# A change to a kernel

A Trainium2 kernel in raw Bass. Each change is traced through the code before it is run; then its result is given, and at the end why.

## The inputs

From the reference program:

~~~python
kernel_name = 'mk_flamingo_gated_d4_seqx_r4_7f4ec8'
~~~

The reference program's inputs, by name, type and shape:

~~~text
x: float32 [4, 512, 256]
ctx_1024: float32 [4, 1601, 256]
mask_Bx1x1xS2_if1: int32 [4, 1, 1, 1601]
g_xattn: float32 [4]
g_ffn: float32 [4]
L0_xattn_Wq: float32 [256, 256]
L0_xattn_bq: float32 [256]
L0_xattn_Wk: float32 [256, 256]
L0_xattn_bk: float32 [256]
L0_xattn_Wv: float32 [256, 256]
L0_xattn_bv: float32 [256]
L0_xattn_Wo: float32 [256, 256]
L0_xattn_bo: float32 [256]
L0_ffn_weight: float32 [256, 256]
L1_xattn_Wq: float32 [256, 256]
L1_xattn_bq: float32 [256]
L1_xattn_Wk: float32 [256, 256]
L1_xattn_bk: float32 [256]
L1_xattn_Wv: float32 [256, 256]
L1_xattn_bv: float32 [256]
L1_xattn_Wo: float32 [256, 256]
L1_xattn_bo: float32 [256]
L1_ffn_gate_w: float32 [8, 256]
L1_ffn_w1: float32 [8, 256, 1024]
L1_ffn_b1: float32 [8, 1024]
L1_ffn_w2: float32 [8, 1024, 256]
L1_ffn_b2: float32 [8, 256]
L2_xattn_Wq: float32 [256, 256]
L2_xattn_bq: float32 [256]
L2_xattn_Wk: float32 [256, 256]
L2_xattn_bk: float32 [256]
L2_xattn_Wv: float32 [256, 256]
L2_xattn_bv: float32 [256]
L2_xattn_Wo: float32 [256, 256]
L2_xattn_bo: float32 [256]
L2_ffn_wg: float32 [256, 8]
L2_ffn_w1: float32 [8, 256, 1024]
L2_ffn_b1: float32 [8, 1024]
L2_ffn_w2: float32 [8, 1024, 256]
L2_ffn_b2: float32 [8, 256]
L3_xattn_Wq: float32 [256, 256]
L3_xattn_bq: float32 [256]
L3_xattn_Wk: float32 [256, 256]
L3_xattn_bk: float32 [256]
L3_xattn_Wv: float32 [256, 256]
L3_xattn_bv: float32 [256]
L3_xattn_Wo: float32 [256, 256]
L3_xattn_bo: float32 [256]
L3_ffn_gate_wi: float32 [256, 1024]
L3_ffn_gate_bi: float32 [1024]
L3_ffn_gate_wo: float32 [1024, 256]
L3_ffn_gate_bo: float32 [256]
L3_ffn_exp_wi: float32 [8, 256, 1024]
L3_ffn_exp_bi: float32 [8, 1024]
L3_ffn_exp_wo: float32 [8, 1024, 256]
L3_ffn_exp_bo: float32 [8, 256]
~~~

## The kernel

This version passes the check below. Parts that the changes do not touch are left out, as marked.

~~~python
from contextlib import ExitStack
from dataclasses import dataclass
import numpy as np
import concourse.bass as bass
import concourse.mybir as mybir
F32, BF16, I32 = mybir.dt.float32, mybir.dt.bfloat16, mybir.dt.int32
U32 = mybir.dt.uint32
ALU, ACT, AX = mybir.AluOpType, mybir.ActivationFunctionType, mybir.AxisListType
B, T, D, S2 = 4, 512, 256, 1601
N = B * T
H, HD = 16, 16
NE, FF = 8, 1024
# ... lines 13 to 15 left out
DC = D // P
# ... lines 17 to 19 left out
MOST = N // P + NE - 1
XTILES = MOST + 3
EPS = 1e-5
CHUNKS = [(c, min(512, S2 - c)) for c in range(0, S2, 512)]
DMA = 16
class Signal:
    def __init__(self, kn, name, step):
        self.sem = kn.ctx.enter_context(kn.nc.semaphore(name))
        self.step, self.base = step, 0
    def at(self, n):
        return self.base + n * self.step
# ... lines 31 to 37 left out
    def sbuf(self, ctx, name, shape, dt=F32):
        self.n_names += 1
        return ctx.enter_context(self.nc.sbuf_tensor(f"{name}_{self.n_names}", shape, dt))
    def psum(self, ctx, name, shape, dt=F32):
        self.n_names += 1
        return ctx.enter_context(self.nc.psum_tensor(f"{name}_{self.n_names}", shape, dt))
    def sema(self, name, step=1):
        if name not in self.semas:
            self.semas[name] = Signal(self, name, step)
        return self.semas[name]
# ... lines 48 to 53 left out
    def fence(self, *ends):
        nc = self.nc
        for sem, value in ends:
            for eng in (nc.tensor, nc.scalar, nc.vector, nc.gpsimd, nc.sync):
                eng.wait_ge(sem, value)
RUNS = ((0, 0, 3), (3, 1, 2), (5, 2, 1))
def store_parts(eng, kind, to, src, sem):
    rows, _, n = src.shape
    for slot, part, many in RUNS:
        of = src[:, 0:many, :] if kind == "k" else src[:, part:part + 1, :].to_broadcast([rows, many, n])
# ... lines 64 to 70 left out
def norm_stats_dve(kn, of, stats, i, lo=0, hi=NT):
# ... lines 72 to 78 left out
def norm_pool(kn, of, lo=0, hi=NT, nth=0):
# ... lines 80 to 83 left out
def norm_dve(kn, of, xn, lo=0, hi=NT, nth=0):
    dve, (_, n_pow, n_x, n_turned, n_kept) = kn.nc.vector, norm_signals(kn, of)
# ... lines 86 to 93 left out
def norm_pe(kn, of, slots, xn, lo=0, hi=NT):
    pe, (_, _, n_x, n_turned, n_kept) = kn.nc.tensor, norm_signals(kn, of)
# ... lines 96 to 104 left out
def norm_act(kn, of, slots, lo=0, hi=NT):
    act, (_, _, _, n_turned, n_kept) = kn.nc.scalar, norm_signals(kn, of)
# ... lines 107 to 111 left out
def norm_close(kn, of, parts=1):
# ... lines 113 to 115 left out
    RING = 4
    def __init__(self, kn, sb, w, slots, order, in_parts, rope, plan):
        self.w, self.slots, self.in_parts, self.rope = w, slots, in_parts, rope
        self.wk, self.wv, self.bk = sb("p_wk", [P, DC, D]), sb("p_wv", [P, DC, D]), sb("p_bk", [P, DC])
        self.at, self.kf = sb("p_ctx", [P, 4, DC, 512]), sb("p_kf", [P, self.RING, 512])
        self.vb = sb("p_vb", [P, 2, 4, D])
# ... lines 122 to 126 left out
        self.chunks, self.splits, s, k = [], dict(pool=0, dve=0), 0, 0
        self.all_slots, self.copied = rope is not None, ()
        self.stores = [0] * self.RING
        self.swaps = [0] * self.RING
        self.parts = []
        for count, engines in plan:
# ... lines 133 to 161 left out
    def keys_of(self, part):
        return [x for c in self.parts[part] for x in c["keys"]]
def prepare_weights_sp(kn, p):
    sp, p_w = kn.nc.sync, kn.sema("p_w", DMA)
    sp.dma_start(p.wk[:], p.w["wk"].rearrange("(c p) n -> p c n", p=P)).then_inc(p_w.sem, DMA)
    sp.dma_start(p.bk[:], p.w["bk"]).then_inc(p_w.sem, DMA)
    sp.dma_start(p.wv[:], p.w["wv"].rearrange("(c p) n -> p c n", p=P)).then_inc(p_w.sem, DMA)
    prepare_load_sp(kn, p, 3)
    if p.rope is not None:
        p_rope = kn.sema("p_rope", DMA)
        sp.dma_start(p.turn[:], p.rope).then_inc(p_rope.sem, DMA)
def prepare_load_sp(kn, p, upto):
    sp, p_full = kn.nc.sync, kn.sema("p_full")
# ... lines 175 to 183 left out
    split, kept = kn.sema("p_split_" + x["by"]), kn.sema(f"p_k{x['k'] % p.RING}", DMA)
# ... lines 185 to 191 left out
def prepare_sp(kn, p, part, leave=0):
    held, chunks = [], p.parts[part]
    for c in chunks:
        if not leave or c["i"] + leave // DC <= chunks[-1]["i"]:
            prepare_load_sp(kn, p, min(c["i"] + 4, len(p.chunks)))
        if c["b"] in p.in_parts:
            for x in c["keys"]:
                held.append(x)
                if len(held) > max(2, leave):
                    prepare_store_sp(kn, p, held.pop(0))
    if leave:
        return held
    for x in held:
        prepare_store_sp(kn, p, x)
def copy_slots(kn, b, j, sem):
    rows = kn.dram["kready"][b, P * j:P * j + P, :, :]
# ... lines 208 to 210 left out
    sp, copied = kn.nc.sync, kn.sema("p_copied", DMA)
    stored = len([x for c in p.chunks if c["end"] <= p.ended(part) for x in c["keys"]])
    for f in range(p.RING):
        kept = kn.sema(f"p_k{f}", DMA)
# ... lines 215 to 220 left out
def prepare_pe(kn, p, part):
    pe, p_full, p_free, p_w = kn.nc.tensor, kn.sema("p_full"), kn.sema("p_free"), kn.sema("p_w", DMA)
    many = len(p.slots)
    pe.wait_ge(p_w.sem, p_w.at(3))
    for c in p.parts[part]:
        f, (c0, n) = c["i"] % 4, CHUNKS[c["n_c"]]
        arrived = kn.sema(f"p_ctx{f}", DMA)
        pe.wait_ge(arrived.sem, arrived.at(c["i"] // 4 + 1))
        for x in c["keys"]:
            j, s = x["j"], x["s"]
            if s >= many:
                pe.wait_ge(p_free.sem, p_free.at(s - many + 1))
            for kc in range(DC):
                m = pe.matmul(p.slots[s % many][:, 0:n], p.wk[:, kc, P * j:P * j + P], p.at[:, f, kc, 0:n],
                              start=kc == 0, stop=kc == DC - 1)
            m.then_inc(p_full.sem, 1)
        for t, s in c["values"]:
            if s >= many:
                pe.wait_ge(p_free.sem, p_free.at(s - many + 1))
            k0 = P * t - c0
            for kc in range(DC):
                m = pe.matmul(p.slots[s % many][0:KW[t], 0:D], p.at[:, f, kc, k0:k0 + KW[t]], p.wv[:, kc, :],
                              start=kc == 0, stop=kc == DC - 1)
            m.then_inc(p_full.sem, 1)
def prepare_act(kn, p, part):
    act, p_full, p_free, p_w = kn.nc.scalar, kn.sema("p_full"), kn.sema("p_free"), kn.sema("p_w", DMA)
    values = kn.dram["values"]
    many = len(p.slots)
    act.wait_ge(p_w.sem, p_w.at(3))
    for c in p.parts[part]:
        c0, n = CHUNKS[c["n_c"]]
        for x in c["keys"]:
            j, s, k = x["j"], x["s"], x["k"]
            f, slot = k % p.RING, p.slots[s % many]
            kept = kn.sema(f"p_k{f}", DMA)
            act.wait_ge(p_full.sem, p_full.at(s + 1))
            if k >= p.RING:
                act.wait_ge(kept.sem, kept.at(x["stored"]))
            i = act.activation(p.kf[:, f, 0:n], slot[:, 0:n], ACT.Identity, bias=p.bk[:, j:j + 1])
            if x["by"] and p.rope is None:
                i = act.activation(p.ks[:, f, 0, 0:n], slot[:, 0:n], ACT.Identity, bias=p.bk[:, j:j + 1])
            i.then_inc(p_free.sem, 1)
            if x["by"] and p.rope is not None:
                swapped = kn.sema(f"p_sw{f}", DMA)
                act.wait_ge(p_free.sem, p_free.at(s + 1))
                for r in (0, P // 2):
                    act.dma_start(p.kr[r:r + P // 2, f, 0:n], p.kf[P // 2 - r:P - r, f, 0:n]).then_inc(swapped.sem, DMA)
            if not x["by"]:
                act.wait_ge(p_free.sem, p_free.at(s + 1))
                act.dma_start(kn.dram["keys"][c["b"], P * j:P * j + P, c0:c0 + n], p.kf[:, f, 0:n]).then_inc(kept.sem, DMA)
        f = c["i"] % 2
        kept = kn.sema(f"p_v{f}", DMA)
        if c["i"] >= 2:
            act.wait_ge(kept.sem, kept.at(c["i"] // 2))
        for i, (t, s) in enumerate(c["values"]):
            act.wait_ge(p_full.sem, p_full.at(s + 1))
            act.copy(p.vb[0:KW[t], f, i, :], p.slots[s % many][0:KW[t], 0:D]).then_inc(p_free.sem, 1)
        h, t0 = KW[t], c["values"][0][0]
        act.wait_ge(p_free.sem, p_free.at(s + 1))
        act.dma_start(values[c["b"], 0:h, t0:t + 1, :], p.vb[0:h, f, 0:t + 1 - t0, :]).then_inc(kept.sem, DMA)
def prepare_split(kn, p, pieces, eng, name):
    if not pieces:
        return
    own = name + "_own"
    p_free, done = kn.sema("p_free"), kn.sema("p_split_" + name)
    for x in pieces:
        if x["by"] != name:
            continue
        f, c0, n = x["k"] % p.RING, x["c0"], x["cols"]
        src = o = p.kf[:, f, 0:n]
        eng.wait_ge(p_free.sem, p_free.at(x["s"] + 1))
        if p.rope is not None:
            swapped, p_rope = kn.sema(f"p_sw{f}", DMA), kn.sema("p_rope", DMA)
            o = p.kr[:, f, 0:n]
            eng.wait_ge(p_rope.sem, p_rope.at(1))
            eng.wait_ge(swapped.sem, swapped.at(2 * x["swap"]))
            eng.tensor_tensor(src, src, p.turn[:, 0, c0:c0 + n], ALU.mult)
            kn.settle(eng, own, eng.tensor_tensor(o, o, p.turn[:, 1, c0:c0 + n], ALU.mult))
            kn.settle(eng, own, eng.tensor_tensor(src, src, o, ALU.add))
        split3(kn, eng, own, kn.cst["ones"][:, 0:1].to_broadcast([P, n]), o, src, [p.ks[:, f, k, 0:n] for k in range(3)],
               p.rope is None).then_inc(done.sem, 1)
def prepare_close(kn, p):
    n = len(p.chunks)
    for name, k in (("p_full", p.n), ("p_free", p.n), ("p_split_pool", p.splits["pool"]), ("p_split_dve", p.splits["dve"])):
        if p.in_parts or "split" not in name:
            kn.sema(name).close(k)
    kn.sema("p_w", DMA).close(3)
    if p.rope is not None:
        kn.sema("p_rope", DMA).close(1)
    for f in range(4):
        kn.sema(f"p_ctx{f}", DMA).close(n // 4)
    names = []
    for k in range(p.RING):
        kn.sema(f"p_k{k}", DMA).close(p.stores[k])
        names.append(f"p_k{k}")
        if p.rope is not None:
            kn.sema(f"p_sw{k}", DMA).close(2 * p.swaps[k])
    if p.copied:
        kn.sema("p_copied", DMA).close(2 * DC * len(p.copied))
        names.append("p_copied")
    for k in range(2):
        kn.sema(f"p_v{k}", DMA).close(n // 2)
        names.append(f"p_v{k}")
    return [(kn.sema(n).sem, kn.sema(n).base) for n in names]
# ... lines 325 to 332 left out
PIECE = 400
# ... lines 334 to 339 stand in the diff
    kind: str
# ... lines 341 to 352 left out
class Plan:
    def __init__(self, rope, mask, ready):
        self.rope, self.mask, self.ready = rope, mask, ready
# ... lines 356 to 359 left out
    def next(self, name, by=1):
        n = self.count.get(name, 0)
        self.count[name] = n + by
# ... lines 363 to 369 stand in the diff
                u.s = self.next("s", 2 if self.rope else 1)
            u.n = self.next("split_" + u.by)
            if kind == "k" and self.ready:
                u.at = self.next(f"kl{u.f}")
            u.before = self.set_of.get(u.f)
            self.set_of[u.f] = u
        elif kind in ("v", "s2"):
            u.s = self.next("s")
        elif kind in ("max", "turn", "sum", "norm", "out", "bias"):
            u.m = self.next("m")
        if kind in ("pv", "turn", "sum", "norm", "take", "peak"):
            u.n = self.next(kind)
        self.units.append(u)
        return u
# ... lines 384 to 406 left out
    def split(self, kind, b, c, n_c, engines):
        n = self.next("split")
        self.add(kind, b=b, j=c, k=n_c, by=engines[n % len(engines)], f=n % (4 if n < 10 and not self.ready else 2))
# ... lines 410 to 440 left out
    def lay_out(self):
        lead, self.late = self.lead, []
# ... lines 443 to 454 left out
        for _ in self.project(0, ("dve",), "q"):
            pass
        self.add("fetch", b=0, g=0, what="q", k=NG, by="qd")
        for _ in keys:
            pass
        self.add("fetch", b=0, g=0, what="k", k=1, by="kd0")
        for kind in ("stats", "scale", "ln"):
# ... lines 462 to 466 left out
        for n, _ in enumerate(self.maxima(0, 0)):
            if n % 2:
                next(v, None)
        for _ in v:
# ... lines 471 to 492 left out
        for gen in (self.normalise(NG - 1, B - 1), self.output(B - 1)):
            for _ in gen:
                pass
    def lay_out_ready(self):
# ... lines 497 to 502 stand in the diff
        self.add("fetch", b=0, g=0, what="q", k=NG, by="qd")
# ... lines 504 to 511 stand in the diff
        peaks = (self.chain(self.maxima(1, 0), self.maxima(2, 0, 0, lead)), MAX_STEPS + lead, 0, JOBS - 1)
        last = ()
        for b in range(B):
            on = b + 1 < B
# ... lines 516 to 537 left out
    def find(self, kind, **f):
        for u in reversed(self.units):
# ... lines 540 to 546 stand in the diff
    with ctx:
        sb = lambda name, shape, dt=F32: kn.sbuf(ctx, name, shape, dt)
        a = HeadBuffers()
        a.w, a.gate, a.scale, a.rope, a.mask, a.plan, a.ready = w, gate, scale, rope, mask, plan, ready
        a.setup = setup
        a.key_loads = 3 if rope is not None else 1
        a.clears = ready and rope is None
# ... lines 554 to 573 left out
        a.e_t = sb("e_t", [P, 2, HG, T])
# ... lines 575 to 580 left out
        a.ot = sb("ot", [P, NG, T])
        a.bvr = a.z[:].rearrange("p (g n) -> p g n", g=NG)
        a.one_sum = kn.cst["sel"][:].rearrange("p (j n) -> p j n", n=P // HG)[:, :, 0]
        a.s_slot = [kn.psum(ctx, f"s{i}", [P, 512]) for i in range(3)]
        a.m_slot = [kn.psum(ctx, f"m{i}", [P, 1024]) for i in range(2)]
        a.pv = kn.psum(ctx, "pv", [P, T])
        if ready:
            a.fill = sb("fill", [R_ALL - R_MASK, S2], BF16)
        else:
            a.ctx_at = [ctxb[:, 0, :, :], ctxb[:, 1, :, :], a.e_t[:, 1, 0:2, :], a.e_t[:, 1, 2:4, :]]
            a.fill = a.vn[:].rearrange("p k g j d -> p (k g j d)").bitcast(BF16)
# ... lines 592 to 597 stand in the diff
                a.split_at.append((a.e_t[:, 0, 2 * f, :], a.e_t[:, 0, 2 * f + 1, :], more[:, f, :, :]))
        a.v_ones = a.v[:, :, :, 0:HG * VW].rearrange("p k g (j c) -> p k g j c", c=VW)
        a.slots = [s[:] for s in a.s_slot]
# ... lines 601 to 607 left out
        sig = kn.sema
# ... lines 609 to 616 left out
        ends = ["x_done", "s_free", "z_full", "r_full", "td"]
        if not ready:
            norm_close(kn, "n", 2)
# ... lines 620 to 626 stand in the diff
def head_dma_counts(a, name):
    a.dmas[name] = a.dmas.get(name, 0) + 1
    return a.dmas[name]
def head_stored(a, u):
    before = a.dmas.get(f"stored{u.f}", 0)
    a.dmas[f"stored{u.f}"] = before + len(RUNS)
    a.stored_of[u.kind, u.b, u.k, u.j] = (u.f, before, before + len(RUNS))
def head_sp(kn, a):
    nc, sp, w, plan = kn.nc, kn.nc.sync, a.w, a.plan
    sig = kn.sema
    rope = a.rope is not None
# ... lines 638 to 641 left out
    split = {n: sig("split_" + n) for n in ("pool", "dve")}
    row = lambda t: t.rearrange("(c p) n -> p c n", p=P)
    n_of = lambda name: head_dma_counts(a, name)
# ... lines 645 to 651 left out
        if u.kind in ("k", "v"):
# ... lines 653 to 670 left out
    for at, u in enumerate(plan.units):
# ... lines 672 to 680 left out
        elif u.kind in ("q", "k"):
# ... lines 682 to 691 left out
        elif u.kind == "fetch":
# ... lines 693 to 705 left out
            if a.mask is not None and "k" in u.what:
                for j in range(HG * u.k):
                    sp.dma_start(a.kaug[R_MASK:R_MASK + 1, u.g + j // HG, j % HG, :],
                                 a.mask[0][u.b:u.b + 1, :]).then_inc(by.sem, DMA)
# ... lines 710 to 717 left out
def head_ready_sp(kn, a, n_of):
    sp, w, plan, sig = kn.nc.sync, a.w, a.plan, kn.sema
    rope = a.rope is not None
    s_full, m_free, td, ld, rows, filled = sig("s_full"), sig("m_free"), sig("td", DMA), sig("ld", DMA), sig("rows", DMA), sig("filled")
    split = {n: sig("split_" + n) for n in ("pool", "dve")}
    stored = [sig(f"stored{f}", DMA) for f in range(2)]
    v_taken, vl, tables, ld_q = sig("v_taken"), sig("vl", DMA), sig("tables", DMA), sig("ld_q", DMA)
    tables_k = sig("tables_k", DMA)
# ... lines 726 to 730 left out
    def store():
        if held:
            x = held.pop()
            (c0, n), to = (CHUNKS[x.k], keys) if x.kind == "k" else ((0, T), queries)
            sp.wait_ge(split[x.by].sem, split[x.by].at(x.n + 1))
            store_parts(sp, x.kind, to[x.b, P * x.j:P * x.j + P, :, c0:c0 + n], a.split_at[x.f][2][:, :, 0:n], stored[x.f].sem)
            head_stored(a, x)
# ... lines 738 to 750 stand in the diff
        n_of("vl")
        n_of("vl")
    for u in plan.units:
        if u.kind == "begin" and u.b == 0:
# ... lines 755 to 757 left out
            if rope:
                sp.dma_start(a.turn[:], a.rope[0][:, :, 0:T]).then_inc(tables.sem, DMA)
                n_of("tables")
            sp.wait_ge(filled.sem, filled.at(1))
            for t, r, h, n in ((a.kaug, R_MAX, R_ALL - R_MAX, S2), (a.qaug, R_MASK, 1, T)):
# ... lines 763 to 775 stand in the diff
            store()
# ... lines 777 to 828 left out
    s_free, done = kn.sema("s_free"), kn.sema("split_" + name)
# ... lines 830 to 833 left out
    live = a.mask is not None and u.kind == "q"
    if a.ready and u.kind == "k":
        arrived, tables = kn.sema(f"kl{u.f}", DMA), kn.sema("tables_k", DMA)
# ... lines 837 to 850 left out
    before = a.stored_of[u.kind, u.b, u.k, u.j][1]
# ... lines 852 to 857 left out
    filled, r_full, m_full, m_free = (kn.sema(n) for n in ("filled", "r_full", "m_full", "m_free"))
# ... lines 859 to 870 left out
        ready = kn.sema("set")
# ... lines 872 to 875 left out
        elif u.kind in ("q", "k") and u.by == "pool":
# ... lines 877 to 887 left out
def head_dve(kn, a):
    dve, plan = kn.nc.vector, a.plan
    m_full, m_free, r_full, nm_full = (kn.sema(n) for n in ("m_full", "m_free", "r_full", "nm_full"))
    ld, td, filled, b_scaled = kn.sema("ld", DMA), kn.sema("td", DMA), kn.sema("filled"), kn.sema("b_scaled")
# ... lines 892 to 903 left out
    for u in plan.units:
        if u.kind in ("q", "k") and u.by == "dve":
# ... lines 906 to 955 left out
        elif u.kind == "sum":
            dve.wait_ge(m_full.sem, m_full.at(u.m + 1))
            if u.n:
                dve.wait_ge(r_full.sem, r_full.at(u.n))
            dve.reciprocal(a.rc[:], a.m_slot[u.m % 2][:, 0:HG * QC]).then_inc(m_free.sem, 1)
        elif u.kind == "norm":
            dve.wait_ge(m_full.sem, m_full.at(u.m + 1))
            if u.b:
                dve.wait_ge(m_full.sem, m_full.at(outs[TT * u.b - 1].m + 1))
            dve.tensor_tensor(a.ot[:, u.g, :], a.z[:], a.m_slot[u.m % 2][:, 0:T], ALU.mult).then_inc(m_free.sem, 1)
        elif u.kind == "out":
            xt = x[:, u.b * TT + u.k, :]
            dve.wait_ge(m_full.sem, m_full.at(u.m + 1))
            dve.scalar_tensor_tensor(xt, a.m_slot[u.m % 2][:, 0:D], a.gate, xt, ALU.mult, ALU.add).then_inc(m_free.sem, 1)
# ... lines 970 to 972 left out
def head_pe(kn, a):
    pe, plan, cst = kn.nc.tensor, a.plan, kn.cst
    s_full, s_free, m_full, m_free = (kn.sema(n) for n in ("s_full", "s_free", "m_full", "m_free"))
    pv_done, z_full, r_full, v_taken, nm_full = (kn.sema(n) for n in ("pv_done", "z_full", "r_full", "v_taken", "nm_full"))
    ld_k, ld, rows, td = (kn.sema(n, DMA) for n in ("ld_k", "ld", "rows", "td"))
    b_scaled, bv_made = kn.sema("b_scaled"), kn.sema("bv_made")
    rope = a.rope is not None
    def take_s(s):
        if s >= 3:
            pe.wait_ge(s_free.sem, s_free.at(s - 2))
# ... lines 983 to 988 left out
    if not a.ready:
        ident = kn.sema("ident", DMA)
        pe.wait_ge(ident.sem, ident.at(1))
        pe.wait_ge(ld_k.sem, ld_k.at(a.dmas["ld_k"]))
    for u in plan.units:
        if u.kind == "mask":
            mask_pe(kn, a)
        elif u.kind == "ln":
            ld_q = kn.sema("ld_q", DMA)
            if not a.ready:
                pe.wait_ge(s_free.sem, s_free.at(u.s))
                norm_pe(kn, "n", a.slots, a.xn, *FIRST_TILES[u.k])
            pe.wait_ge(ld_q.sem, ld_q.at(a.dmas["ld_q"]))
            pe.wait_ge(b_scaled.sem, b_scaled.at(1))
        elif u.kind == "q" or u.kind == "k" and not a.ready:
# ... lines 1004 to 1013 left out
            for t, wt in enumerate(weights):
                slot = take_s(u.s + t)
# ... lines 1016 to 1021 stand in the diff
            pe.wait_ge(cd.sem, cd.at(k))
            slot = take_s(u.s)
            pe.wait_ge(ld.sem, ld.at(a.dmas["ld"]))
# ... lines 1025 to 1029 left out
        elif u.kind == "max":
            if (u.b, u.g) not in started:
                started.add((u.b, u.g))
                if len(started) == 1:
                    pe.wait_ge(rows.sem, rows.at(a.dmas["rows"]))
# ... lines 1035 to 1101 left out
def head_act(kn, a):
    act, plan = kn.nc.scalar, a.plan
    s_full, s_free, m_free, pv_done = (kn.sema(n) for n in ("s_full", "s_free", "m_free", "pv_done"))
    z_full, v_taken, b_scaled, filled = (kn.sema(n) for n in ("z_full", "v_taken", "b_scaled", "filled"))
    ld_k = kn.sema("ld_k", DMA)
    rope = a.rope is not None
    norms = [x for x in plan.units if x.kind == "norm"]
    if not a.ready:
        first_loads_act(kn, a)
        act.wait_ge(ld_k.sem, ld_k.at(a.dmas["ld_k"]))
        act.wait_ge(filled.sem, filled.at(2))
    for u in plan.units:
# ... lines 1114 to 1121 left out
        elif u.kind == "q" or u.kind == "k" and not a.ready:
# ... lines 1123 to 1130 left out
            for t, (to, b_) in enumerate(zip((kf, kr), bias)):
# ... lines 1132 to 1134 left out
                if direct:
                    before = a.stored_of[u.kind, u.b, u.k, u.j][1]
                    if before:
                        stored = kn.sema(f"stored{u.f}", DMA)
# ... lines 1139 to 1144 stand in the diff
                act.wait_ge(v_taken.sem, v_taken.at(NG * u.b))
            act.copy(a.vn[0:KW[u.k], u.k, :, :, :].rearrange("p g j d -> p (g j d)"),
                     a.s_slot[u.s % 3][0:KW[u.k], 0:D]).then_inc(s_free.sem, 1)
        elif u.kind == "take":
# ... lines 1149 to 1151 left out
            else:
                last = [x for x in plan.units if x.kind == "v" and x.b == u.b][-1]
                act.wait_ge(s_free.sem, s_free.at(last.s + 1))
# ... lines 1155 to 1160 left out
        elif u.kind == "s2":
# ... lines 1162 to 1165 left out
            act.activation(a.e_t[0:KW[u.k], e % 2, u.j, :], a.s_slot[u.s % 3][0:KW[u.k], :],
                           ACT.Exp).then_inc(s_free.sem, 1)
# ... lines 1168 to 1173 left out
def clear_act(kn, a, nth):
    act, cleared = kn.nc.scalar, kn.sema("cleared", DMA)
# ... lines 1176 to 1183 left out
class Folded:
    BATCHES = (2, 3, 0, 1)
    PAIRS = -(-KT // 2)
    RING = 4
    def __init__(self, kn, ctx, w):
        sb = lambda name, shape, dt=F32: kn.sbuf(ctx, name, shape, dt)
        self.w, self.scale = w, 1.0 / D ** 0.5
# ... lines 1191 to 1216 left out
    sp, f_v, f_q = kn.nc.sync, kn.sema("f_v", DMA), kn.sema("f_q", DMA)
# ... lines 1218 to 1227 left out
    sp, f_full = kn.nc.sync, kn.sema("f_full")
# ... lines 1229 to 1246 left out
    for kind, b, t, s in f.parts[part]:
# ... lines 1248 to 1278 left out
    for kind, b, t, s in f.parts[part]:
# ... lines 1280 to 1302 left out
        kept = kn.sema(f"f_out{r}", DMA)
# ... lines 1304 to 1310 left out
    ends = ["f_free"]
# ... lines 1312 to 1322 left out
        sb = lambda name, shape, dt=F32: kn.sbuf(ctx, name, shape, dt)
        a = WideBuffers()
        a.f, a.gate, a.scale = f, gate, f.scale
        a.kT, a.v = f.kT, sb("v", [P, 2, KT, D])
        a.qT = sb("qT", [P, DC, T])
        a.e_t = sb("e_t", [P, 2, S2])
# ... lines 1329 to 1372 left out
    a.at = {p[:4]: p[4] for p in plan}
def wide_sp(kn, a):
    sp = kn.nc.sync
# ... lines 1376 to 1387 left out
    y_full, y_free, x_done = kn.sema("y_full"), kn.sema("y_free"), kn.sema("x_done")
    row = f.row[:, 0:D].rearrange("p (a d) -> p a d", a=1).to_broadcast([P, QC, D])
    kn.settle(dve, own, dve.tensor_tensor(f.bob[:], f.bob[:], f.bo[:], ALU.add))
    for kind, b, qc, k0, _ in a.plan:
# ... lines 1392 to 1423 left out
    y_full, y_free, t_full, t_free = (kn.sema(n) for n in ("y_full", "y_free", "t_full", "t_free"))
# ... lines 1425 to 1428 left out
    for kind, b, k, n_c, t in a.plan:
# ... lines 1430 to 1471 left out
def wide_act(kn, a):
    act, f = kn.nc.scalar, a.f
    peak, exped = kn.sema("peak"), kn.sema("exped")
    y_full, t_full, t_free, sc_full = (kn.sema(n) for n in ("y_full", "t_full", "t_free", "sc_full"))
    for kind, b, k, n_c, t in a.plan:
        n = b * QC + k
        slot = a.t_slot[t % 3]
        if kind == "q":
# ... lines 1480 to 1482 left out
            act.activation(a.qT[:, k, :], slot[:, 0:T], ACT.Identity, bias=f.row[:, D + 1 + k:D + 2 + k],
                           scale=a.scale).then_inc(t_free.sem, 1)
# ... lines 1485 to 1491 left out
        elif kind == "turn":
# ... lines 1493 to 1497 left out
            act.copy(a.eT[0:h, k % 2, n_c:n_c + last, :],
                     slot[0:h, 0:P * last].rearrange("p (k n) -> p k n", n=P)).then_inc(t_free.sem, 1)
# ... lines 1500 to 1503 left out
def quantised_linear(kn, weight, hadamard, gate, ahead, rope):
    ctx = ExitStack()
    with ctx:
        sb = lambda name, shape, dt=F32: kn.sbuf(ctx, name, shape, dt)
        a = QuantBuffers()
        a.weight, a.hadamard, a.gate = weight, hadamard, gate
# ... lines 1510 to 1515 left out
        a.sc = sb("sc", [P, 2, 4, QG])
# ... lines 1517 to 1524 stand in the diff
        a.slots = [s[:] for s in a.t_slot + a.y_slot]
# ... lines 1526 to 1531 left out
        for name, n in (("zero_made", 1), ("wq_made", 1), ("t_full", DC + 2 * QN), ("t_free", DC + 2 * QN), ("xc_made", QN), ("h_full", QN),
                        ("h_free", QN), ("levels", QN), ("xq_made", QN), ("y_full", 2 * QN), ("y_free", 2 * QN)):
            kn.sema(name).close(n)
        kn.sema("ld", DMA).close(2)
        norm_close(kn, "n")
        norm_close(kn, "c")
        zeroed = kn.sema("zeroed", DMA)
        kn.fence((zeroed.sem, zeroed.at(XTILES)), *((kn.sema(n).sem, kn.sema(n).base) for n in ("y_free", "t_free", "xq_made")), *prepare_close(kn, a.p))
def quant_sp(kn, a):
    sp, ld, zeroed = kn.nc.sync, kn.sema("ld", DMA), kn.sema("zeroed", DMA)
    sp.dma_start(a.wt[:], a.weight.rearrange("(c p) n -> p c n", p=P)).then_inc(ld.sem, DMA)
    sp.dma_start(a.hd[:], a.hadamard.rearrange("(c p) n -> p c n", p=P)).then_inc(ld.sem, DMA)
    prepare_weights_sp(kn, a.p)
    zero_made = kn.sema("zero_made")
    sp.wait_ge(zero_made.sem, zero_made.at(1))
    for part in range(len(a.p.parts)):
        prepare_sp(kn, a.p, part)
        for n in range(min(XTILES, 6 * part), min(XTILES, 6 * part + 6)):
            sp.dma_start(kn.dram["xs"][P * n:P * n + P, :], a.zero[:]).then_inc(zeroed.sem, DMA)
def quant_pool(kn, a):
    pool, levels, xq_made, t_full = kn.nc.gpsimd, kn.sema("levels"), kn.sema("xq_made"), kn.sema("t_full")
    norm_pool(kn, "n")
    for i in range(QN):
# ... lines 1555 to 1560 left out
        pool.tensor_tensor(a.xq[:, u, :, :], q, h, ALU.add).then_inc(xq_made.sem, 1)
    norm_pool(kn, "c")
def quant_dve(kn, a):
# ... lines 1564 to 1566 left out
    xq_made, y_full, y_free = kn.sema("xq_made"), kn.sema("y_full"), kn.sema("y_free")
# ... lines 1568 to 1587 left out
    def quantised(i):
# ... lines 1589 to 1591 left out
        if i >= 2:
            dve.wait_ge(xq_made.sem, xq_made.at(i - 1))
# ... lines 1594 to 1603 left out
    split = lambda part: prepare_split(kn, a.p, a.p.keys_of(part), dve, "dve")
    quantised(0)
    split(2)
    for i in range(QN):
# ... lines 1608 to 1610 left out
        for h in range(2):
            xt = x[:, i * QG + 2 * h:i * QG + 2 * h + 2, :]
            dve.wait_ge(y_full.sem, y_full.at(2 * i + h + 1))
            dve.scalar_tensor_tensor(xt, a.y_slot[h][:].rearrange("p (g n) -> p g n", n=D), a.gate, xt, ALU.mult,
                                     ALU.add).then_inc(y_free.sem, 1)
        split(4 + 2 * i if i + 1 < QN else 9)
        dve.wait_ge(y_free.sem, y_free.at(2 * i + 2))
        for n in range(i * QG, i * QG + QG):
# ... lines 1619 to 1625 stand in the diff
    h_full, h_free, t_full, t_free, y_full, y_free = (kn.sema(n) for n in ("h_full", "h_free", "t_full", "t_free", "y_full", "y_free"))
    prepare_pe(kn, a.p, 0)
# ... lines 1628 to 1635 left out
    pe.wait_ge(t_free.sem, t_free.at(DC))
# ... lines 1637 to 1645 left out
    def product(i):
        u = i % 2
        pe.wait_ge(xq_made.sem, xq_made.at(i + 1))
        for h in range(2):
            pe.wait_ge(t_free.sem, t_free.at(DC + 2 * i + h - 1))
# ... lines 1651 to 1654 left out
        for h in range(2):
            pe.wait_ge(t_free.sem, t_free.at(DC + 2 * i + h + 1))
            if i:
                pe.wait_ge(y_free.sem, y_free.at(2 * i + h - 1))
# ... lines 1659 to 1665 left out
    for i in range(QN):
        if i + 1 < QN:
            rotated(i + 1)
            prepare_pe(kn, a.p, 3 + 2 * i)
        product(i)
        prepare_pe(kn, a.p, 4 + 2 * i if i + 1 < QN else 9)
# ... lines 1672 to 1678 stand in the diff
    h_full, h_free, t_full, t_free, y_full = (kn.sema(n) for n in ("h_full", "h_free", "t_full", "t_free", "y_full"))
    flat = lambda t: t.rearrange("p g n -> p (g n)")
    prepare_act(kn, a.p, 0)
    norm_act(kn, "n", a.slots)
    prepare_act(kn, a.p, 1)
    for c in range(DC):
        act.wait_ge(t_full.sem, t_full.at(c + 1))
        act.copy(a.wqT[:, :, P * c:P * c + P],
                 a.t_slot[c][:, 0:D].rearrange("p (c n) -> p c n", c=DC)).then_inc(t_free.sem, 1)
    def rotated(i):
# ... lines 1689 to 1693 left out
        if i >= 2:
            act.wait_ge(xq_made.sem, xq_made.at(i - 1))
        act.copy(flat(a.xh[:, u, :, :]), a.h_slot[0][:]).then_inc(h_free.sem, 1)
    rotated(0)
    prepare_act(kn, a.p, 2)
    for i in range(QN):
# ... lines 1700 to 1705 left out
        for h in range(2):
            act.wait_ge(t_full.sem, t_full.at(DC + 2 * i + h + 1))
            act.copy(a.xqT[:, u, 2 * h:2 * h + 2, :, :].rearrange("p g c n -> p (g c n)"),
# ... lines 1709 to 1715 stand in the diff
class ExpertBuffers:
    pass
def experts(kn, w, gate, kind, ahead, fold):
    ctx = ExitStack()
    with ctx:
        sb = lambda name, shape, dt=F32: kn.sbuf(ctx, name, shape, dt)
        a = ExpertBuffers()
        a.w, a.gate, a.kind = w, gate, kind
# ... lines 1724 to 1738 left out
        a.h_slot = [kn.psum(ctx, f"h{i}", [P, FC * P]) for i in range(2)]
        a.y_slot = [kn.psum(ctx, f"y{i}", [P, 512]) for i in range(2)]
# ... lines 1741 to 1751 stand in the diff
                         a.w1[:, 1, :, :].rearrange("p c f -> p (c f)"), (1, 7, 13, 7))
# ... lines 1753 to 1761 left out
        for name, n in (("h_full", a.M), ("hT_made", a.M), ("y_full", a.M), ("y_free", a.M),
                        ("t_full", a.M), ("t_free", a.M), ("lg_full", 1), ("lg_free", 1), ("lg_exp", 1), ("oh_made", 1), ("rank_full", 1), ("placed", 1), ("routed", 1),
                        ("taken", NT)):
            kn.sema(name).close(n)
        for name, n in a.dmas.items():
            kn.sema(name, DMA).close(n)
        norm_close(kn, "n")
        norm_close(kn, "c")
        kn.fence(*((kn.sema(n).sem, kn.sema(n).base) for n in ("taken", "y_free")),
                 *(prepare_close(kn, a.p) if a.p else fold_close(kn, a.f) if a.f else ()))
def expert_dma(a, name):
    a.dmas[name] = a.dmas.get(name, 0) + 1
    return a.dmas[name]
def expert_of(eng, a, m):
    return eng.value_load(a.tile_e[0:1, m:m + 1], min_val=0, max_val=NE - 1)
def experts_sp(kn, a):
# ... lines 1778 to 1780 left out
    t_full, y_free = kn.sema("t_full"), kn.sema("y_free")
# ... lines 1782 to 1785 left out
    with kn.nc.allow_non_contiguous_dma("biases: small"):
        sp.dma_start(a.b1[:, 0:NE, :], w["b1"]).then_inc(small.sem, DMA)
        sp.dma_start(a.gw[:], w["gate"]).then_inc(small.sem, DMA)
# ... lines 1789 to 1806 left out
    def load(m):
        if m >= 2:
            sp.wait_ge(t_full.sem, t_full.at(m - 1))
        sp.dma_start(a.xt[:, m % 2, :], kn.dram["xs"][P * m:P * m + P, :]).then_inc(xl[m % 2].sem, DMA)
        expert_dma(a, f"xl{m % 2}")
    def store(m):
        sp.wait_ge(y_free.sem, y_free.at(m + 1))
        sp.dma_start(kn.dram["ys"][P * m:P * m + P, :], a.y[:, m % 2, :]).then_inc(yl[m % 2].sem, DMA)
# ... lines 1815 to 1821 left out
    for m in range(1, a.M + 1):
# ... lines 1823 to 1826 left out
        if a.p and m % 3 == 1 and 0 <= n < DC * len(a.p.copied):
# ... lines 1828 to 1834 stand in the diff
    wl, yl = [kn.sema(f"wl{p}", DMA) for p in range(2)], [kn.sema(f"yl{p}", DMA) for p in range(2)]
    got = [kn.sema(f"got{p}", DMA) for p in range(AHEAD)]
    h_full, taken = kn.sema("h_full"), kn.sema("taken")
# ... lines 1838 to 1842 left out
    pool.wait_ge(zeroed.sem, zeroed.at(XTILES))
# ... lines 1844 to 1872 left out
def experts_dve(kn, a):
# ... lines 1874 to 1877 left out
    placed, routed, taken = kn.sema("placed"), kn.sema("routed"), kn.sema("taken")
    y_full, y_free = (kn.sema(n) for n in ("y_full", "y_free"))
# ... lines 1880 to 1910 left out
    oh, rank, tot, base, ends, slot_f, valid = a.oh, a.rank, a.tot, a.base, a.ends, a.slot_f, a.valid
# ... lines 1912 to 1956 left out
    kn.settle(dve, own, dve.tensor_scalar(te[:, 0, :], cst["starts"][0:1, :], ends[0:1, 0:1], None, ALU.is_ge))
    for e in range(1, NE - 1):
        kn.settle(dve, own, dve.scalar_tensor_tensor(te[:, e % 2, :], cst["starts"][0:1, :], ends[0:1, e:e + 1],
# ... lines 1960 to 1970 stand in the diff
            if m >= 3:
                dve.wait_ge(yl[(m - 1) % 2].sem, yl[(m - 1) % 2].at((m - 1) // 2))
            projected(m - 1, a.b2[:, bass.ds(e, 1), :].rearrange("p a n -> p (a n)"))
    for n in range(NT):
        dve.wait_ge(got[n % AHEAD].sem, got[n % AHEAD].at(n // AHEAD + 1))
        if n:
# ... lines 1977 to 1993 stand in the diff
    xl, wl = [kn.sema(f"xl{p}", DMA) for p in range(2)], [kn.sema(f"wl{p}", DMA) for p in range(2)]
    h_full, hT_made, y_full, y_free = (kn.sema(n) for n in ("h_full", "hT_made", "y_full", "y_free"))
    t_full, t_free, lg_full, oh_made = (kn.sema(n) for n in ("t_full", "t_free", "lg_full", "oh_made"))
# ... lines 1997 to 2002 left out
    pe.wait_ge(small.sem, small.at(a.dmas["small"]))
# ... lines 2004 to 2011 left out
    def down(i, w2):
        pe.wait_ge(hT_made.sem, hT_made.at(i + 1))
        if i >= 2:
            pe.wait_ge(y_free.sem, y_free.at(i - 1))
# ... lines 2016 to 2031 left out
    if a.p:
        prepare_pe(kn, a.p, 2)
        p_free = kn.sema("p_free")
# ... lines 2035 to 2041 left out
    def turn(m):
        if m >= 2:
            pe.wait_ge(t_free.sem, t_free.at(m - 1))
# ... lines 2045 to 2049 left out
    for m in range(a.M + 1):
        if m + 1 < a.M:
            turn(m + 1)
        if m < a.M:
            pe.wait_ge(t_free.sem, t_free.at(m + 1))
# ... lines 2055 to 2059 left out
    if a.p:
        prepare_pe(kn, a.p, 3)
    if a.f:
        fold_pe(kn, a.f, 3)
# ... lines 2064 to 2071 stand in the diff
    h_full, hT_made, y_full = (kn.sema(n) for n in ("h_full", "hT_made", "y_full"))
    t_full, t_free = kn.sema("t_full"), kn.sema("t_free")
# ... lines 2074 to 2078 left out
    act.wait_ge(small.sem, small.at(a.dmas["small"]))
# ... lines 2080 to 2097 left out
    def turn(m):
# ... lines 2099 to 2101 left out
        act.copy(a.xtT[:, m % 2, :, :], a.bank[m % 2][:, 0:D].rearrange("p (c n) -> p c n", c=DC)).then_inc(t_free.sem, 1)
# ... lines 2103 to 2108 left out
    if a.p:
        prepare_act(kn, a.p, 3)
# ... lines 2111 to 2118 stand in the diff
GATED_ROWS = NE * REGION + CHOICES * N
CLEARED = GATED_ROWS // REGION + CHOICES
# ... lines 2121 to 2491 left out
def mask_dve(kn, a):
    dve, cst, own = kn.nc.vector, kn.cst, "dve_own"
    mask, row_made = kn.sema("mask", DMA), kn.sema("row_made")
# ... lines 2495 to 2506 left out
def mask_sp(kn, a):
    sp, maskrow, row_made = kn.nc.sync, kn.sema("maskrow", DMA), kn.sema("row_made")
    sp.wait_ge(row_made.sem, row_made.at(1))
    sp.dma_start(kn.dram["maskrow"], a.row).then_inc(maskrow.sem, DMA)
def mask_pe(kn, a):
    pe, dg_made, live_full = kn.nc.tensor, kn.sema("dg_made"), kn.sema("live_full")
    pe.wait_ge(dg_made.sem, dg_made.at(1))
    pe.matmul(a.pv[:, 0:B], kn.cst["ones"][0:B, :], a.dg[:], start=True, stop=True).then_inc(live_full.sem, 1)
# ... lines 2515 to 2523 left out
def build(nc, a):
    with ExitStack() as ctx:
# ... lines 2526 to 2533 left out
        for n, s, dt in (("xs", [XTILES * P + 2 * N, D], F32), ("ys", [XTILES * P, D], F32), ("xregion", [GATED_ROWS, D + 1], F32), ("yback", [CHOICES * N + GATED_TILES * P, D], F32),
# ... lines 2535 to 2537 left out
            kn.dram[n] = nc.dram_tensor(n, s, dt).ap()
        for layer in range(4):
            w = {n: a[f"L{layer}_{n}"] for n in ("wq", "bq", "wk", "bk", "wv", "bo") + (("woa", "bva") if layer < 3 else ("wo", "bv"))}
# ... lines 2541 to 2553 stand in the diff
            if layer == 0:
                quantised_linear(kn, a["L0_weight"], a["hadamard"], g_f, ahead, a["ropep"])
# ... lines 2556 to 2631 left out
~~~

## The check

Each version is built for the chip and then run in the instruction-level simulator with its race detector on. The run must end, and the outputs must be finite and agree with the reference within bounds. A version can fail by a data race, a semaphore race, a deadlock, NaN or inf, wrong values, a read of memory that it has not written, or a refusal by the build. The simulator fills memory that was never written with NaN and refuses most reads of bytes that still belong to an earlier tile.

## Change 1, to the kernel above

~~~diff
--- before.py
+++ after.py
@@ -334,6 +334,7 @@
 JOBS = HG * KT
 MAX_STEPS = 2 * HG * QC + 2
 READY = (0, 1)
+LEFT = (3,)
 FIRST_TILES = ((0, TT), (TT, NT))
 @dataclass
 class Unit:
@@ -363,7 +364,7 @@
         return n
     def add(self, kind, **f):
         u = Unit(kind, **f)
-        if kind == "ln":
+        if kind in ("ln", "prep"):
             u.s = self.count.get("s", 0)
         if kind in ("q", "k"):
             if kind == "q" or not self.ready:
@@ -497,6 +498,7 @@
         lead = self.lead
         self.add("begin", b=0)
         self.add("fetch", b=0, g=0, what="k", k=1, by="kd0")
+        self.add("prep_loads")
         self.add("ln")
         for c in range(DC):
             self.split("q", 0, c, 0, ("dve", "pool"))
@@ -504,8 +506,10 @@
         self.add("loads", b=0)
         for g in range(1, NG):
             self.add("fetch", b=0, g=g, what="k", k=1, by=f"kd{g}")
+        self.add("prep", k=0)
         for _ in self.maxima(0, 0):
             pass
+        self.add("prep", k=1)
         self.add("bias")
         for g in range(NG):
             self.add("take", b=0, g=g)
@@ -540,7 +544,7 @@
             if u.kind == kind and all(v == {"b": u.b, "g": u.g, "k": u.k, "j": u.j}[n] for n, v in f.items()):
                 return u
         return None
-def head_attention(kn, w, gate, scale, rope, mask, ready, setup):
+def head_attention(kn, w, gate, scale, rope, mask, ready, setup, late):
     nc = kn.nc
     plan = Plan(rope is not None, mask is not None, ready)
     ctx = ExitStack()
@@ -592,6 +596,13 @@
             a.mi, a.off, a.any = sb("mi", [B, S2], I32), sb("off", [B, S2]), sb("any", [B, 1])
             a.row, a.dg = a.mi[:].bitcast(BF16)[:, 0:S2], sb("dg", [B, B])
             more = a.fill[:, 2 * S2:2 * S2 + 6 * 512].rearrange("p (f a n) -> p f a n", f=2, a=3)
+        a.p = None
+        if ready:
+            room = dict(p_ctx=a.e_t[:].rearrange("p a j n -> p (a j n)").rearrange("p (f c n) -> p f c n", c=DC, n=512), p_kf=a.ot)
+            if rope is not None:
+                room["p_vb"] = a.turn_k[:].rearrange("p t n -> p (t n)")[:, 0:2 * 4 * D].rearrange("p (f t n) -> p f t n", f=2, n=D)
+            a.p = Prepared(kn, lambda name, shape, dt=F32: room[name] if name in room else sb(name, shape, dt), late,
+                           [a.pv[:]] + [s[:] for s in a.s_slot], LEFT, (), None, ((3, ("",)), (1, ("",))))
         a.split_at = [(kf[:, f, :], kr[:, f, :], ks[:, f, :, :]) for f in range(2)]
         if not ready:
             for f in range(2):
@@ -620,7 +631,8 @@
             setup_close(kn)
             ends += ["maskrow", "live_made", "const"]
         cleared = kn.sema("cleared", DMA)
-        kn.fence(*((kn.sema(n).sem, kn.sema(n).base) for n in ends), *(((cleared.sem, cleared.at(CLEARED)),) if a.clears else ()))
+        kn.fence(*((kn.sema(n).sem, kn.sema(n).base) for n in ends), *(((cleared.sem, cleared.at(CLEARED)),) if a.clears else ()),
+                 *(prepare_close(kn, a.p) if a.p else ()))
 class HeadBuffers:
     def __init__(self):
         self.dmas = {}
@@ -738,13 +750,27 @@
     def load(x):
         arrived, (c0, n) = sig(f"kl{x.f}", DMA), CHUNKS[x.k]
         kf, kr, _ = a.split_at[x.f]
+        if rope and "tables_k" not in a.dmas:
+            left_values()
+            sp.dma_start(a.turn_k[:], a.rope[1]).then_inc(tables_k.sem, DMA)
+            n_of("tables_k")
         src = kn.dram["keys"][x.b, P * x.j:P * x.j + P, c0:c0 + n]
+        if x.b in LEFT:
+            for f in range(a.p.RING):
+                kept = sig(f"p_k{f}", DMA)
+                sp.wait_ge(kept.sem, kept.at(a.p.stores[f]))
         sp.dma_start(kf[:, 0:n], src).then_inc(arrived.sem, DMA)
         for r in (0, P // 2) if rope else ():
             sp.dma_start(kr[r:r + P // 2, 0:n], src[P // 2 - r:P - r, :]).then_inc(arrived.sem, DMA)
         for _ in range(a.key_loads):
             n_of(f"kl{x.f}")
+    def left_values():
+        for f in range(2):
+            kept = sig(f"p_v{f}", DMA)
+            sp.wait_ge(kept.sem, kept.at(len(a.p.chunks) // 2))
     def values_of(b):
+        if b in LEFT:
+            left_values()
         sp.dma_start(a.vn[:, 0:KT - 1, :, :, :].rearrange("p k g j d -> p k (g j d)"), values[b, :, 0:KT - 1, :]).then_inc(vl.sem, DMA)
         sp.dma_start(a.vn[0:KW[-1], KT - 1, :, :, :].rearrange("p g j d -> p (g j d)"),
                      values[b, 0:KW[-1], KT - 1, :]).then_inc(vl.sem, DMA)
@@ -763,13 +789,13 @@
                 sp.dma_start(t[r:r + h, :, :, :].rearrange("p g j n -> p (g j) n"),
                              a.fill[0:h, 0:n].rearrange("p (a n) -> p a n", a=1).to_broadcast([h, H, n])).then_inc(rows.sem, DMA)
                 n_of("rows")
+        elif u.kind == "prep_loads":
+            prepare_weights_sp(kn, a.p)
+            prepare_sp(kn, a.p, 0)
         elif u.kind == "loads":
             for t, src in ((a.woa, w["woa"]), (a.bva, w["bva"]), (a.bob, w["bo"].rearrange("(a n) -> a n", a=1).to_broadcast([P, D]))):
                 sp.dma_start(t[:], src).then_inc(ld.sem, DMA)
                 n_of("ld")
-            if rope:
-                sp.dma_start(a.turn_k[:], a.rope[1]).then_inc(tables_k.sem, DMA)
-                n_of("tables_k")
             sp.wait_ge(filled.sem, filled.at(2))
             values_of(0)
         elif u.kind in ("q", "k"):
@@ -1016,6 +1042,12 @@
                 for kc in range(DC):
                     m = pe.matmul(slot[:, 0:n], wt[:, kc, P * u.j:P * u.j + P], rhs(kc), start=kc == 0, stop=kc == DC - 1)
                 m.then_inc(s_full.sem, 1)
+        elif u.kind == "prep":
+            pe.wait_ge(s_free.sem, s_free.at(u.s))
+            prepare_pe(kn, a.p, u.k)
+            p_free = kn.sema("p_free")
+            if u.k == 1:
+                pe.wait_ge(p_free.sem, p_free.at(a.p.n))
         elif u.kind == "v":
             f, k = a.ctx_of[u.b, u.j]
             cd = kn.sema(f"ctx{f}", DMA)
@@ -1139,6 +1171,8 @@
                         act.wait_ge(stored.sem, stored.at(before))
                     i = act.activation(ks[:, 0, 0:n], slot[:, 0:n], ACT.Identity, bias=b_[:, u.j:u.j + 1], scale=mul)
                 i.then_inc(s_free.sem, 1)
+        elif u.kind == "prep":
+            prepare_act(kn, a.p, u.k)
         elif u.kind == "v":
             act.wait_ge(s_full.sem, s_full.at(u.s + 1))
             if u.b:
@@ -1517,8 +1551,8 @@
         a.stats = sb("stats", [P, NT, 6])
         a.h_slot = [kn.psum(ctx, "h", [P, QG * D])]
         a.p_slot = [kn.psum(ctx, f"p{i}", [P, 512]) for i in range(2)]
-        a.p = Prepared(kn, sb, ahead, [s[:] for s in a.p_slot], (2, 0, 3, 1), READY, rope,
-                       (*((1, ("dve",)) for _ in range(9)), (3, ("dve",)), (4, ("dve",))))
+        a.p = Prepared(kn, sb, ahead, [s[:] for s in a.p_slot], (2, 0, 1), READY, rope,
+                       (*((1, ("dve",)) for _ in range(9)), (3, ("dve",))))
         a.t_slot = [kn.psum(ctx, f"t{i}", [P, 2 * D]) for i in range(2)]
         a.y_slot = [kn.psum(ctx, f"y{i}", [P, 2 * D]) for i in range(2)]
         a.zero = sb("zero", [P, D])
@@ -1619,7 +1653,6 @@
             at = norm_tile_dve(kn, a.stats, n)
     norm_stats_dve(kn, "c", a.stats, at)
     norm_dve(kn, "c", a.xn)
-    split(10)
 def quant_pe(kn, a):
     pe, cst = kn.nc.tensor, kn.cst
     ld, wq_made, xc_made, xq_made = kn.sema("ld", DMA), kn.sema("wq_made"), kn.sema("xc_made"), kn.sema("xq_made")
@@ -1672,7 +1705,6 @@
     pe.wait_ge(t_free.sem, t_free.at(DC + 2 * QN))
     pe.wait_ge(y_free.sem, y_free.at(2 * QN))
     norm_pe(kn, "c", a.slots, a.xn)
-    prepare_pe(kn, a.p, 10)
 def quant_act(kn, a):
     act = kn.nc.scalar
     xc_made, xq_made = kn.sema("xc_made"), kn.sema("xq_made")
@@ -1709,7 +1741,6 @@
                      a.t_slot[h][:]).then_inc(t_free.sem, 1)
         prepare_act(kn, a.p, 4 + 2 * i if i + 1 < QN else 9)
     norm_act(kn, "c", a.slots)
-    prepare_act(kn, a.p, 10)
 LAMBDA, ALPHA = 1.0507009873554804934193349852946, 1.6732632423543772848170429916717
 CAP = N // NE
 AHEAD = 8
@@ -1741,11 +1772,10 @@
         a.slots = [s[:] for s in a.bank + a.y_slot]
         a.p = None
         if ahead:
-            a.p = Prepared(kn, sb, ahead, [s[:, 512 * i:512 * i + 512] for s in a.h_slot for i in range(2)], range(B),
-                           READY, None,
-                           ((2, ("pool",)), (1, ("dve",)), (5, ("dve",)), (6, ("dve",)), (2, ("dve",))))
-            if a.p.in_parts:
-                a.p.copied = (0, 1)
+            a.p = Prepared(kn, sb, ahead, [s[:, 512 * i:512 * i + 512] for s in a.h_slot for i in range(2)],
+                           [b for b in range(B) if b not in LEFT], READY, None,
+                           ((2, ("pool",)), (1, ("dve",)), (5, ("dve",)), (4, ("dve",))))
+            a.p.copied = READY
         a.f = fold
         if fold:
             fold.lay_out([s[:, 512 * i:512 * i + 512] for s in a.h_slot for i in range(2)],
@@ -1828,7 +1858,6 @@
             prepare_copy_sp(kn, a.p, a.p.copied[n // DC], n % DC, 2)
     if a.p:
         prepare_sp(kn, a.p, 3)
-        prepare_sp(kn, a.p, 4)
 def experts_pool(kn, a):
     pool, w = kn.nc.gpsimd, a.w
     scatter, zeroed, placed, routed = kn.sema("scatter", DMA), kn.sema("zeroed", DMA), kn.sema("placed"), kn.sema("routed")
@@ -1960,11 +1989,9 @@
                                                      te[:, 1 - e % 2, :], ALU.is_ge, ALU.add))
     dve.tensor_copy(a.tile_e[:], te[:, (NE - 2) % 2, :]).then_inc(routed.sem, 1)
     dve.wait_ge(routed.sem, routed.at(1))
-    left = []
     if a.p and a.p.in_parts:
         for part in (1, 2):
             prepare_split(kn, a.p, a.p.keys_of(part), dve, "dve")
-        left = a.p.keys_of(3)
     for m in range(a.M + 1):
         if m:
             e = expert_of(dve, a, m - 1)
@@ -1977,17 +2004,11 @@
             dve.wait_ge(taken.sem, taken.at(n))
         dve.scalar_tensor_tensor(x[:, n, :], a.xn[:, n % AHEAD, :], a.wk[:, n:n + 1], x[:, n, :],
                                  ALU.mult, ALU.add).then_inc(taken.sem, 1)
-        if n % 4:
-            prepare_split(kn, a.p, left[0:1], dve, "dve")
-            left = left[1:]
         if n:
             norm_tile_dve(kn, a.next_stats, n - 1)
-    prepare_split(kn, a.p, left, dve, "dve")
     dve.wait_ge(taken.sem, taken.at(NT))
     norm_stats_dve(kn, "c", a.next_stats, norm_tile_dve(kn, a.next_stats, NT - 1))
     norm_dve(kn, "c", a.xn_part)
-    if a.p and a.p.in_parts:
-        prepare_split(kn, a.p, a.p.keys_of(4), dve, "dve")
 def experts_pe(kn, a):
     pe, cst = kn.nc.tensor, kn.cst
     small, ld_w = (kn.sema(n, DMA) for n in ("small", "ld_w"))
@@ -2064,8 +2085,6 @@
     pe.wait_ge(t_free.sem, t_free.at(a.M))
     pe.wait_ge(y_free.sem, y_free.at(a.M))
     norm_pe(kn, "c", a.slots, a.xn_part)
-    if a.p:
-        prepare_pe(kn, a.p, 4)
 def experts_act(kn, a):
     act, kind = kn.nc.scalar, a.kind
     small, lg_free, lg_exp, routed = kn.sema("small", DMA), kn.sema("lg_free"), kn.sema("lg_exp"), kn.sema("routed")
@@ -2111,8 +2130,6 @@
     if a.f:
         fold_act(kn, a.f, 3)
     norm_act(kn, "c", a.slots)
-    if a.p:
-        prepare_act(kn, a.p, 4)
 REGION = N
 CHOICES = 2
 GATED_TILES = CHOICES * N // P + NE - 1
@@ -2541,13 +2558,14 @@
             if layer == 1:
                 w |= {n: a[f"L1_{n}"] for n in ("wqr", "bqr")}
             w |= dict(ctxT=a["ctxT"], kparts=kn.dram["kparts"], qparts=kn.dram["qparts"])
+            here = ahead if layer else None
             ahead = dict(ctxT=a["ctxT"], **{n: a[f"L{layer + 1}_{n}"] for n in ("wk", "bk", "wv")}) if layer < 2 else None
             if layer == 0:
                 ahead |= dict(wk=a["L1_wkp"], bk=a["L1_bkp"])
             g_x, g_f = kn.gates[:, layer:layer + 1], kn.gates[:, 4 + layer:5 + layer]
             if layer < 3:
                 head_attention(kn, w, g_x, 1 / 16 if layer == 2 else 1 / 4, (a["rope"], a["ropep"]) if layer == 1 else None,
-                               (kn.dram["maskrow"], kn.live) if layer else None, layer > 0, a)
+                               (kn.dram["maskrow"], kn.live) if layer else None, layer > 0, a, here)
             else:
                 wide_attention(kn, fold, g_x)
                 folded.close()
~~~

### Trace

1. Hunks in order.
 - `LEFT = (3,)` is new, and `add` also gives `prep` units `u.s`.
 - `lay_out_ready` gains `prep_loads`, `prep` 0 and `prep` 1.
 - `head_attention` takes `late`.
 - `a.p` is built for ready layers: `p_ctx` lies over `a.e_t`, `p_kf` over `a.ot`, `p_vb` over `a.turn_k` when rope; PSUM slots are `a.pv` and the three `s_slot`.
 - The closing fence takes in `prepare_close`.
 - SP: `tables_k` moves into `load`, with waits on `p_k` and `p_v`; `prep_loads` issues the loads.
 - PE and ACT get `prep` branches.
 - Quant drops batch 3 and part 10.
 - Experts drop batch 3, part 4 and the `left` splits; `copied = READY`.
 - `build` passes `here`.

2. Quant counts. Three batches of four chunks make 12 chunks, and the plan is nine ones and a three, also 12, so parts are 0 to 9. Order (2, 0, 1) puts batch 2 in parts 0–3, batch 0 in 4–7 and batch 1 in 8 and 9. DVE calls `split(4 + 2 * i ...)` for 4, 6, 8 and 9; the calls for 3, 5 and 7 would be among omitted lines that the diff leaves alone. `n // 4` is 3 and `n // 2` is 6, both exact. Zero stores reach `6 * part + 6` = 60 at part 9, above XTILES = 16 + 8 - 1 + 3 = 26, so `zeroed.at(XTILES)` is still met.

3. Can part 9 of quant hang now that its keys need splitting? ACT at its fifth key of the part needs a store by SP, which needs a DVE split. DVE reaches `split(9)` after `y_full` of the last product, which PE issues before `prepare_pe(kn, a.p, 9)`. `prepare_sp` holds two keys and stores the rest as splits arrive. No cycle appears.

4. Experts. The plan 2 + 1 + 5 + 4 = 12 matches batches 0, 1, 2. Batches 0 and 1 are the first 8 chunks, parts 0 to 2, split by pool and by DVE in `for part in (1, 2)`. Part 3 is batch 2, which is not in READY, so the removed `left` list held no keys to split. The SP, PE, ACT and DVE calls for part 4 go together.

5. Shapes of the overlays. `p_ctx` needs 4 × 2 × 512 = 4096 elements; `a.e_t` is `[P, 2, HG, T]`, and with HG = 4 that is 4096, f = 4. `a.ot` is `[P, NG, T]` = [P, 4, 512], exactly `p_kf`. `p_vb` needs 2048 elements of `turn_k`, whose declaration is left out. Without rope it is a fresh 8 KiB per partition, beside about 4 KiB of weights. The total for the head cannot be formed.

6. SP start. `prep_loads` loads weights (`p_w` to 3) and chunks 0 to 3; `min(c["i"] + 4, len(p.chunks))` stops at 4, one chunk per ring place. Batch 3 is not in `in_parts`, here `()`, so SP stores nothing. ACT stores with `if not x["by"]`, since the plan names `""`.

7. PSUM. `pe.wait_ge(s_free.sem, s_free.at(u.s))` covers every earlier `s` use. Part 0 has 6 keys and 12 values; part 1 has 2 keys and 1 value, so `p.n` = 21. Reuse waits on `p_free`. Between the parts, `maxima` uses `m_slot`, not these banks. After part 1, PE waits `p_free.at(a.p.n)`, so later scores and `pv` products find the slots drained. Closed.

8. `e_t` reuse. PE's reads of `p.at` end before its wait for 21. The `s2` matmuls follow on PE, and ACT's `Exp` into `e_t` follows their `s_full`. That orders read before overwrite.

9. `turn_k` reuse. The value stores increment `p_v0` and `p_v1` twice each: chunks 0, 2 and 1, 3. `left_values` waits for `len(a.p.chunks) // 2` = 2 on both before `sp.dma_start(a.turn_k[:], a.rope[1])`. The stores have finished reading. The place of the first `load` call is among omitted lines; the printed plan puts the prep units early, so no hang is shown.

10. DRAM reads. Batch 3's keys are loaded after `kept.at(a.p.stores[f])` for all four ring places, and its values after `left_values()`. Both read-after-write pairs close.

11. `a.ot` reuse: who orders ACT's last key stores before DVE's write? There are 8 keys in a ring of 4, so keys 0–3 use places 0–3 and keys 4–7 use them again. ACT issues `act.dma_start(kn.dram["keys"]..., p.kf[:, f, 0:n]).then_inc(kept.sem, DMA)`, which reads `a.ot`. Keys 4–7 each wait for the first store of the place. Nothing in `prepare_act` waits for the second store.

12. The later writer is DVE in `norm`: `dve.tensor_tensor(a.ot[:, u.g, :], a.z[:], ...)`. Its waits are `m_full.at(u.m + 1)` and, only `if u.b`, the earlier batch's `out`. For b = 0, g = 0 only the first stands. It leads back to a PE matmul, and through ACT's work at most to ACT having issued its DMAs. PE's `p_free.at(21)` is raised by ACT's activations and copies, not by the stores. For group g the write covers place g, read by store k = 4 + g.

13. Could another wait supply the order? The printed waits on the second `p_k` value are the closing fence and `if x.b in LEFT` in `load`. The latter precedes a load of batch 3's keys. `keys` is `loaded(b + 2)`, which gives batch 3 only at b = 1, so batch 3's keys appear to come after batch 0's first `norm`; the exact placement is omitted. In the rope layer `left_values` precedes the first key load, but it waits on `p_v`, a different DMA's semaphore. The Trainium skill's DMA page states that completion is not FIFO per issuing engine, so a finished value store need not prove an earlier key store finished on every engine. In the layer without rope `load` does not even wait on `p_v` for batch 2.

14. Does elapsed time close it? Many matmuls lie between, so the bytes would probably be intact in practice, but distance is not an ordering edge and the race detector is on. The omitted DVE lines contain no change, and nothing there could be waiting on the head's new `p_k`.

15. Closing counts. Head `p_ctx` closes at 1, `p_v` at 2, `p_k` at its stores, `p_w` at 3; the fence waits on `p_k` and `p_v`. `p_split` is skipped as `in_parts` is empty. These agree with the increments. `here` is the previous layer's `ahead`, with `wk=a["L1_wkp"]` for layer 1, the weights quant used for batch 3.

16. Weighing. Counts, PSUM, `e_t`, `turn_k` and DRAM close; space in the head stays unformed. The remaining fault is the DVE `norm` write of batch 0 into `a.ot` against ACT's second-round key store reading `p.kf`, which no printed wait orders. It should be met first in layer 1. The forecast is a data race, with the omitted unit placement as the main doubt.

Verdict before the run: it fails with a data race (chance of passing: 30 in 100).

### Result

The version failed with a data race.

~~~text
RaceCondition: Single-core race (core 0)
WRITE(kaug_96) without proper synchronization with prior op WRITE(xq_62) which is DVE instruction #1033, but this WRITE is only synchronized with DVE instructions through #1029. The current op is SDMA packets on HWDGE queue of SP (qSPDynamicHW) engines 0,1,2 (#319 on engine 0).
Prior Instruction I-10440 : DVE TensorScalarPtr out=[dt.float32@xq_62_set+768:[[2048, 128], [1, 256]]] in=[dt.float32@x_1_set+768:[[4096, 128], [1, 256]], dt.float32@mv_12_set+6:[[32, 128], [1, 1]], dt.float32@rstd_13_set+3:[[16, 128], [1, 1]]] op0=AluOpType.subtract reverse0=False op1=AluOpType.mult reverse1=False apply_transpose=False is_tensor_scalar_addr=False is_scalar_tensor_tensor=False is_tensor_tensor_scan=False negate_second_output=False  update:S[c_x]++1
Current Instruction I-11347 :  SP DMACopy wait:S[filled]>=3 out=[dt.bfloat16@kaug_96_set+2484752:[[25616, 3], [1601, 16], [1, 1601]]] in=[dt.bfloat16@fill_115_set:[[1601, 3], [0, 16], [1, 1601]]] queue=qSPDynamicHW mode=Copy oob_is_err=True cce_op=AluOpType.bypass single_packet=False ant_dge_precooked=False  update:S[rows]+=16
~~~

## Trying a fix

The SP DMA (I-11347) writes the `rows` fill into `kaug_96` behind `filled` >= 3. The older write is DVE #1033, on `xq_62`, whose update is `c_x`: the closing norm `norm_dve(kn, "c", a.xn)`. Only DVE through #1029 is ordered. The `quantised_linear` fence names no signal of that norm. ACT formerly ran part 10 after `norm_act(kn, "c", ...)`, so its stores in `prepare_close` covered the norm; deleting part 10 uncovered it. `experts` likewise loses part 4. Both fences must wait for the last norm signal, `n_kept`, which closes the DVE, PE, ACT chain; a wait at the fill alone would leave other reused bytes open. The same slip, bytes reused without a wait, stands in steps 11 to 13: `norm` needs the second `p_k` store of its place.

~~~diff
--- before.py
+++ after.py
@@ -989,4 +989,7 @@
             if u.b:
                 dve.wait_ge(m_full.sem, m_full.at(outs[TT * u.b - 1].m + 1))
+            if a.p and not u.b:
+                kept = kn.sema(f"p_k{u.g}", DMA)
+                dve.wait_ge(kept.sem, kept.at(a.p.stores[u.g]))
             dve.tensor_tensor(a.ot[:, u.g, :], a.z[:], a.m_slot[u.m % 2][:, 0:T], ALU.mult).then_inc(m_free.sem, 1)
         elif u.kind == "out":
@@ -1571,5 +1574,7 @@
         norm_close(kn, "c")
         zeroed = kn.sema("zeroed", DMA)
-        kn.fence((zeroed.sem, zeroed.at(XTILES)), *((kn.sema(n).sem, kn.sema(n).base) for n in ("y_free", "t_free", "xq_made")), *prepare_close(kn, a.p))
+        n_kept = norm_signals(kn, "c")[-1]
+        kn.fence((zeroed.sem, zeroed.at(XTILES)), (n_kept.sem, n_kept.base),
+                 *((kn.sema(n).sem, kn.sema(n).base) for n in ("y_free", "t_free", "xq_made")), *prepare_close(kn, a.p))
 def quant_sp(kn, a):
     sp, ld, zeroed = kn.nc.sync, kn.sema("ld", DMA), kn.sema("zeroed", DMA)
@@ -1798,5 +1803,6 @@
         norm_close(kn, "n")
         norm_close(kn, "c")
-        kn.fence(*((kn.sema(n).sem, kn.sema(n).base) for n in ("taken", "y_free")),
+        n_kept = norm_signals(kn, "c")[-1]
+        kn.fence((n_kept.sem, n_kept.base), *((kn.sema(n).sem, kn.sema(n).base) for n in ("taken", "y_free")),
                  *(prepare_close(kn, a.p) if a.p else fold_close(kn, a.f) if a.f else ()))
 def expert_dma(a, name):
~~~

After `norm_close(kn, "c")` the base of `n_kept` should be its final count, so every engine passes the fence only behind the whole norm. The DVE wait uses the same count as `load` and precedes the close of `p_k`; the stores need nothing from `norm`, so no cycle shows. No SBUF is added. The risks are the left-out body of `norm_signals`, and a further fault in the new head units, whose placement is partly left out. Chance of passing: 66 in 100.

The patched version passed the check.

The run confirms that the three waits build, end and leave no race; it was not run on a chip. It tests no hunk alone, so the `experts` fence and the wait in `norm` are not proven needed. That `n_kept` closes the chain rested on left-out bodies. The patch cures the reported fault and keeps the change. It adds one order in the head: DVE holds each first `norm` write until its place is stored.

## Why change 1 failed

Freed SBUF should be reused only behind waits or explicit drains, at a fence or elsewhere, that cover its last accesses; the rule comes from the code and the message. Before the change the stores of part 10, awaited through `prepare_close`, protected the closing norm as a side effect. The Trainium skill's page "Trainium Architecture — The Big Picture" calls unsynced concurrent access to the same memory a real hazard, so the data could be wrong on a chip too.

The trace in hindsight. The verdict was right, but by a wrong cause: the trace blamed `a.ot`, while the run stopped earlier, at the `kaug` fill. Step 16 is false: "The remaining fault is the DVE `norm` write" overlooks the quant fence, and "It should be met first in layer 1" went untested. Steps 2 and 4 counted the removed parts correctly but did not ask which order they carried. The fault of steps 11 to 13 is possible but was never run to failure: the patched version makes DVE await each place's `p_k` stores before the first `norm` write there, so it cannot show in that version. Step 13 leaned on omitted unit placement, and it asked for the end of the key store where the later write needs only its read: within one ring a later store's write comes after an earlier store's read, though nothing is ordered across engines. Step 5 left the head's space total unformed; the patched version keeps these overlays, which settles that it builds.

To carry over. When trailing work is removed from a phase whose closing fence waits on that work's stores, check which earlier accesses only that work ordered, and whether the fence still covers them before the SBUF is reused.
